# Rework of the adjacency mixer's schedule: window pacing, final-result buffer, last-strip column sums, centring and affine order

A Trainium2 kernel in raw Bass, reviewed for correctness before it was run.

## The reference

~~~python
import numpy as np
import jax
import jax.numpy as jnp
def _softmax(x, axis=-1):
    return jax.nn.softmax(x, axis=axis)
def _gelu(x):
    return jax.nn.gelu(x, approximate=True)
def _silu(x):
    return jax.nn.silu(x)
def _sigmoid(x):
    return jax.nn.sigmoid(x)
def _layernorm(x, axis=-1, eps=1e-05):
    m = jnp.mean(x, axis=axis, keepdims=True)
    v = jnp.var(x, axis=axis, keepdims=True)
    return (x - m) / jnp.sqrt(v + eps)
def _scatter_add(tgt, idx, src, axis=0):
    return tgt.at[idx].add(src)
def _segment_sum(src, seg, n):
    return jax.ops.segment_sum(src, seg, n)
kernel_name = 'mk_adj_preln_d2_adj_r2_67130c'
def setup_inputs(seed: int=0):
    np.random.seed(seed)
    _w = jnp.asarray
    def _rec_inputs():
        import jax
        import jax.numpy as jnp
        _gk = jax.random.key(seed)
        x = -0.000929 + 1 * jax.random.normal(jax.random.fold_in(_gk, 1), (8, 2048, 64), jnp.float32)
        _a = jax.random.bernoulli(jax.random.fold_in(_gk, 2), 0.00195312, (8, 2048, 2048))
        _a = jnp.logical_or(_a, jnp.swapaxes(_a, -1, -2))
        _a = jnp.logical_or(_a, jnp.eye(2048, dtype=bool))
        _af = _a.astype(jnp.float32)
        _af = _af * jax.random.uniform(jax.random.fold_in(_gk, 3), (8, 2048, 2048), jnp.float32, 0.05, 1)
        adj = _af
        return (x, adj)
    x, adj = _rec_inputs()
    def _L0_gnn_setup():
        import jax, jax.numpy as jnp
        import numpy as np
        B, N, C, R = (4, 2048, 64, 16)
        EPS = 1e-12
        key = jax.random.key(seed)
        k_x, k_w, k_u = jax.random.split(key, 3)
        x = jax.random.normal(k_x, (B, N, C), dtype=jnp.float32)
        W = jax.random.uniform(k_w, (B, N, N), dtype=jnp.float32)
        U = 0.01 * jax.random.normal(k_u, (N, R), dtype=jnp.float32)
        w_scale = jnp.asarray(1.0, dtype=jnp.float32)
        return {'x': x, 'W': W, 'U': U, 'w_scale': w_scale}
    _L0_gnn_all = _L0_gnn_setup()
    _L0_gnn_in = {k: v for k, v in _L0_gnn_all.items() if k in ('U', 'w_scale')}
    del _L0_gnn_all
    def _L1_gnn_setup():
        import jax, jax.numpy as jnp
        import numpy as np
        B, N, D, L = (128, 325, 64, 3)
        EPS = 1e-05
        key = jax.random.key(seed)
        k = jax.random.split(key, 6)
        X = jax.random.normal(k[0], (B, N, D), dtype=jnp.float32)
        adj = jax.random.uniform(k[1], (B, N, N), dtype=jnp.float32)
        limit = float(np.sqrt(6.0 / (D + D)))
        W = jax.random.uniform(k[2], (L, D, D), minval=-limit, maxval=limit, dtype=jnp.float32)
        b = jnp.zeros((L, D), dtype=jnp.float32)
        gamma = jnp.ones((L, D), dtype=jnp.float32)
        beta = jnp.zeros((L, D), dtype=jnp.float32)
        return {'X': X, 'adj': adj, 'W': W, 'b': b, 'gamma': gamma, 'beta': beta}
    _L1_gnn_all = _L1_gnn_setup()
    _L1_gnn_in = {k: v for k, v in _L1_gnn_all.items() if k in ('W', 'b', 'gamma', 'beta')}
    del _L1_gnn_all
    return {'x': x, 'adj': adj, 'L0_gnn_U': _L0_gnn_in['U'], 'L0_gnn_w_scale': _L0_gnn_in['w_scale'], 'L1_gnn_W': _L1_gnn_in['W'], 'L1_gnn_b': _L1_gnn_in['b'], 'L1_gnn_gamma': _L1_gnn_in['gamma'], 'L1_gnn_beta': _L1_gnn_in['beta']}
def reference(x, adj, L0_gnn_U, L0_gnn_w_scale, L1_gnn_W, L1_gnn_b, L1_gnn_gamma, L1_gnn_beta):
    import jax
    import jax.numpy as jnp
    def _L0_gnn_ref(x, W, U, w_scale):
        import jax, jax.numpy as jnp
        import numpy as np
        B, N, C, R = (4, 2048, 64, 16)
        EPS = 1e-12
        Ws = 0.5 * (W + jnp.swapaxes(W, -1, -2))
        A = jax.nn.sigmoid(U @ U.T)
        K = Ws * A[None, :, :]
        deg = jnp.maximum(K.sum(axis=-1), EPS)
        d = jax.lax.rsqrt(deg)
        K = K * d[:, :, None] * d[:, None, :]
        return w_scale * jnp.einsum('bnm,bmc->bnc', K, x)
    def _L1_gnn_ref(X, adj, W, b, gamma, beta):
        import jax, jax.numpy as jnp
        import numpy as np
        B, N, D, L = (128, 325, 64, 3)
        EPS = 1e-05
        h = X
        for l in range(L):
            hw = jnp.einsum('bnd,de->bne', h, W[l])
            agg = jnp.einsum('bji,bjd->bid', adj, hw) + b[l]
            y = agg + h
            mu = jnp.mean(y, axis=-1, keepdims=True)
            var = jnp.mean(jnp.square(y - mu), axis=-1, keepdims=True)
            yn = (y - mu) * jax.lax.rsqrt(var + EPS) * gamma[l] + beta[l]
            h = jax.nn.relu(yn)
        return h
    h = jnp.maximum(_layernorm(x, axis=-1), 0.0)
    x = x + _L0_gnn_ref(h, adj, L0_gnn_U, L0_gnn_w_scale)
    h = jnp.maximum(_layernorm(x, axis=-1), 0.0)
    x = x + _L1_gnn_ref(h, adj, L1_gnn_W, L1_gnn_b, L1_gnn_gamma, L1_gnn_beta)
    return x
_drawn_inputs = setup_inputs
def setup_inputs(seed=0):
    import zlib
    import numpy as np
    out = dict(_drawn_inputs(seed))
    spreads = {'L1_gnn_b': (0.0, 0.1), 'L1_gnn_gamma': (1.0, 0.2), 'L1_gnn_beta': (0.0, 0.1)}
    factors = {'L0_gnn_U': 64.0}
    for name, (base, spread) in spreads.items():
        noise = np.random.default_rng([zlib.crc32(name.encode()), seed]).standard_normal(out[name].shape)
        drawn = base * np.exp(spread * noise) if base else spread * noise
        out[name] = jnp.asarray(drawn.astype(out[name].dtype))
    for name, factor in factors.items():
        out[name] = (out[name] * factor).astype(out[name].dtype)
    return out
~~~

## The kernel before

This version passed the check below.

~~~python
import concourse.bass as bass
from concourse import mybir
from contextlib import ExitStack
def adjacency_mixer_kernel(nc, x, adj, U, w_scale, W, bias, gamma, beta, out):
    fp32 = mybir.dt.float32
    bf16 = mybir.dt.bfloat16
    ALU = mybir.AluOpType
    ACT = mybir.ActivationFunctionType
    AX = mybir.AxisListType
    B, N, C = x.shape
    R = U.shape[1]
    L = W.shape[0]
    P = 128
    T = N // P
    CH = 512
    NC = N // CH
    TC = CH // P
    HT = T // 2
    HC = HT * C
    DEG_EPS = 1e-12
    LN_EPS = 1e-5
    BUILD = [(j, c) for j in range(T) for c in range(j // TC + 1)]
    NB = len(BUILD)
    AFFINE = 4
    OUTS = 2 + 2 * L
    def build_cols(j, c):
        return min((c + 1) * TC, j + 1) * P - c * CH
    def strip(j):
        return j * (j + 1) // 2 * P
    def flipped(i, c):
        return list(range(max(TC * c, i + 1), TC * (c + 1)))
    FLIPS = [[(half, i, 2 * half + odd) for half in range(2) for i in range(T) if flipped(i, 2 * half + odd)]
             for odd in range(2)]
    NF = [len(f) for f in FLIPS]
    NF0 = [sum(half == 0 for half, _, _ in f) for f in FLIPS]
    TURNS = [min(2 * T, max(8 + 2 * min(u, TC) + max(u - TC, 0), 0)) for u in range(NB + 1)]
    LAST_LEAVES = (TURNS.index(2 * T) + 3, TURNS.index(2 * T) + 8)
    LAST_NORMS = [u + 1 for u in LAST_LEAVES]
    RING = 4
    ctx = ExitStack()
    with ctx:
        def sb(name, shape, dt=fp32):
            return ctx.enter_context(nc.sbuf_tensor(name, shape, dt))
        def sem(name):
            return ctx.enter_context(nc.semaphore(name))
        Wt = sb("adjacency", [P, T, N])
        Kt = sb("k_lower", [P, strip(T)])
        ul = sb("u_left", [P, N], bf16)
        ur = sb("u_right", [P, N], bf16)
        xr = sb("x_residual", [P, T * C])
        hA = sb("h_a", [P, T * C])
        hB = sb("h_b", [P, T * C])
        G = sb("product_out", [P, CH])
        ident = sb("ident", [P, P])
        wl = sb("weights_twice", [P, L, 2 * C])
        bs = sb("bias_rows", [P, L, C])
        gs = sb("gamma_rows", [P, L, C])
        be = sb("beta_rows", [P, L, C])
        ws = sb("w_scale_col", [P, 1])
        ones = sb("ones", [P, 32])
        expo = sb("minus_half", [P, T])
        rows = sb("row_sums", [P, T, NC])
        deg = sb("degree", [P, T])
        dis = sb("degree_rsqrt", [P, T])
        dout = sb("degree_out", [P, T])
        rd = sb("norm_times_degree", [P, T])
        mean = sb("mean", [P, HT])
        var = sb("variance", [P, 2, HT])
        rstd = sb("rstd", [P, 2, HT])
        x_var = sb("x_variance", [P, T])
        x_rstd = sb("x_rstd", [P, T])
        KIND = 8
        cat = [Kt[:, m * T * P:(m + 1) * T * P].rearrange("p (t k) -> p t k", t=T) for m in range(2)]
        u_in = hA[:, 0:T * R].rearrange("p (t r) -> p t r", t=T)
        u_rest = [hA[:, (1 + m) * T * R:(2 + m) * T * R].rearrange("p (t r) -> p t r", t=T) for m in range(2)]
        u_part = [hB[:, m * T * R // 2:(m + 1) * T * R // 2].bitcast(bf16).rearrange("p (t r) -> p t r", t=T)
                  for m in range(3)]
        x_new = Kt[:, strip(T) - T * C:strip(T)]
        h1 = Kt[:, 0:T * C]
        turned_sb = hA[:, :].rearrange("p (s n) -> p s n", s=2)
        acc = ctx.enter_context(nc.psum_tensor("acc", [P, 2, CH], fp32))
        ring = ctx.enter_context(nc.psum_tensor("ring", [P, RING, CH], fp32))
        col = ctx.enter_context(nc.psum_tensor("column_sums", [P, CH], fp32))
        yps = ctx.enter_context(nc.psum_tensor("y_psum", [P, CH], fp32))
        w_in = [sem(f"strip_in_{j}") for j in range(T)]
        u_loaded = sem("u_loaded")
        const_in = sem("const_in")
        x_in = sem("x_in")
        xr_in = sem("xr_in")
        out_stored = sem("out_stored")
        wl_zeroed = sem("wl_zeroed")
        ident_made = sem("ident_made")
        ones_made = sem("ones_made")
        u_split = sem("u_split")
        u_turned = sem("u_turned")
        u_ready = sem("u_ready")
        gate_in = sem("gate_in")
        gated = sem("gated")
        turned_in = sem("turned_in")
        summed = sem("summed")
        k_made = sem("k_made")
        cols_summed = sem("cols_summed")
        cols_out = sem("cols_out")
        cols_turned = sem("cols_turned")
        deg_made = sem("deg_made")
        dis_made = sem("dis_made")
        dh_made = sem("dh_made")
        flip_in = [sem(f"flip_in_{side}") for side in ("even", "odd")]
        flip_out = [sem(f"flip_out_{side}") for side in ("even", "odd")]
        flip_used = [sem(f"flip_used_{side}") for side in ("even", "odd")]
        acc_done = sem("acc_done")
        g_out = sem("g_out")
        y_done = sem("y_done")
        x_centred = sem("x_centred")
        x_squared = sem("x_squared")
        x_var_made = sem("x_var_made")
        x_rstd_made = sem("x_rstd_made")
        x_moved = sem("x_moved")
        centred = sem("centred")
        squared = sem("squared")
        var_made = sem("var_made")
        rstd_made = sem("rstd_made")
        h_made = sem("h_made")
        strip_free = sem("strip_free")
        affine = sem("affine_step")
        affined = sem("affined")
        result = sem("result")
        step = sem("vector_step")
        def half(ap, p):
            return ap[:, p * HC:(p + 1) * HC]
        def tiles(ap):
            return ap.rearrange("p (t c) -> p t c", c=C)
        def over_c(ap):
            return ap.unsqueeze(2).broadcast_to([P, HT, C])
        def over_t(ap):
            return ap.unsqueeze(1).broadcast_to([P, HT, C])
        reads = [h1, hA[:, :], hB[:, :]]
        writes = [hA[:, :], hB[:, :], hA[:, :]]
        block = ctx.enter_context(nc.Block())
        @block.sync
        def _(sp):
            def load_x(b, dst, loaded):
                sp.dma_start(tiles(dst), x[b].rearrange("(t p) c -> p t c", p=P)).then_inc(loaded, 16)
            def load_strip(b, j):
                sp.dma_start(Wt[:, j, :], adj[b, j * P:(j + 1) * P, :]).then_inc(w_in[j], 16)
            sp.dma_start(u_in, U.rearrange("(t p) r -> p t r", p=P)).then_inc(u_loaded, 16)
            load_x(0, x_new, x_in)
            load_strip(0, 0)
            for q in range(2):
                sp.wait_ge(wl_zeroed, 1)
                sp.dma_start(wl[q * C:(q + 1) * C, :, q * C:(q + 1) * C], W.rearrange("l d e -> d l e")).then_inc(const_in, 16)
            for rows_sb, src in ((bs, bias), (gs, gamma), (be, beta)):
                sp.dma_start(rows_sb[:, :, :], src.partition_broadcast(P)).then_inc(const_in, 16)
            sp.dma_start(ws[:, :], w_scale.partition_broadcast(P)).then_inc(const_in, 16)
            load_x(0, xr[:, :], xr_in)
            for j in range(1, T):
                load_strip(0, j)
            def store(b):
                sp.wait_ge(result, 2 * b + 2)
                sp.dma_start(out[b].rearrange("(t p) c -> p t c", p=P), tiles(hA[:, :])).then_inc(out_stored, 16)
            with sp.Fori(0, B - 1) as b:
                sp.wait_ge(centred, OUTS * b + 2)
                load_x(b + 1, x_new, x_in)
                for j in range(T):
                    if j < T - 1:
                        sp.wait_ge(strip_free, (T - 1) * b + j + 1)
                    else:
                        sp.wait_ge(acc_done, OUTS * (b + 1))
                    load_strip(b + 1, j)
                store(b)
                sp.wait_ge(out_stored, 16 * (b + 1))
                load_x(b + 1, xr[:, :], xr_in)
            store(B - 1)
            sp.wait_ge(out_stored, 16 * B)
        @block.tensor
        def _(pe):
            def product(bank, h, j, c):
                o = C * (c % 2)
                return nc.tensor.matmul(acc[o:o + C, bank, :], h[:, j * C:(j + 1) * C],
                                        Wt[:, j, c * CH:(c + 1) * CH], start=(j == 0), stop=(j == T - 1))
            def layer_step(b, l, j, halves=(0, 1)):
                for p in halves:
                    if j == 0:
                        pe.wait_ge(g_out, OUTS * b + 2 * l + p + 1)
                    if j % HT == 0:
                        pe.wait_ge(h_made, 2 * L * b + 2 * l + j // HT + 1)
                    for c in (2 * p, 2 * p + 1):
                        m = product(p, reads[l], j, c)
                    if j == T - 1:
                        m.then_inc(acc_done, 1)
                return m
            def leave(b, n):
                pe.wait_ge(g_out, OUTS * b + n + 1)
                if n == 0:
                    pe.wait_ge(deg_made, b + 1)
                else:
                    pe.wait_ge(var_made, OUTS * b + n)
                rhs = ident[:, :] if n < 2 else wl[:, (n - 2) // 2, :]
                by_chunk = yps[:, :].rearrange("p (a k c) -> p a k c", a=2, c=C)
                for k in range(TC):
                    m = nc.tensor.matmul(by_chunk[:, :, k, :], G[:, k * P:(k + 1) * P], rhs, start=True, stop=True)
                m.then_inc(y_done, 1)
            def build_transposes(b, u):
                j, c = BUILD[u]
                if c == 0:
                    pe.wait_ge(w_in[j], 16 * (b + 1))
                if u == 0:
                    pe.wait_ge(x_var_made, 2 * b + 2)
                if u >= 2 or not isinstance(b, int):
                    pe.wait_ge(summed, NB * b + u - 1)
                for k in range(build_cols(j, c) // P):
                    m = nc.tensor.transpose(ring[:, 2 + u % 2, k * P:(k + 1) * P],
                                            Wt[:, c * TC + k, j * P:(j + 1) * P], ident[:, :])
                m.then_inc(turned_in, 1)
            def build_gate(b, u):
                j, c = BUILD[u]
                n = build_cols(j, c)
                if u >= 2 or not isinstance(b, int):
                    pe.wait_ge(k_made, NB * b + u - 1)
                nc.tensor.matmul(ring[:, u % 2, 0:n], ul[:, j * P:(j + 1) * P], ur[:, c * CH:c * CH + n],
                                 start=True, stop=True).then_inc(gate_in, 1)
            def column_sums(b, j):
                pe.wait_ge(k_made, NB * b + BUILD.index((j, j // TC)) + 1)
                for c in range((j - 1) // TC + 1):
                    n = min(CH, (j - c * TC) * P)
                    m = nc.tensor.matmul(col[32 * c:32 * c + 32, 0:n], ones[:, :],
                                         Kt[:, strip(j) + c * CH:strip(j) + c * CH + n],
                                         start=(j == c * TC + 1), stop=(j == T - 1), skip_group_check=True)
                if j == T - 1:
                    m.then_inc(cols_summed, 1)
            def column_sums_after(b, u):
                if u >= 0:
                    j, c = BUILD[u]
                    if 0 < j < T - 1 and c == j // TC:
                        column_sums(b, j)
            def build_tail(b):
                column_sums(b, T - 1)
                pe.wait_ge(cols_out, 2 * b + 2)
                if not isinstance(b, int):
                    pe.wait_ge(var_made, OUTS * b)
                by_chunk = yps[:, 0:T].rearrange("p (c k) -> p c k", k=TC)
                for k in range(TC):
                    n = NC if k < TC - 1 else NC - 1
                    m = nc.tensor.matmul(by_chunk[:, 0:n, k], G[0:32 * n, k * P:(k + 1) * P],
                                         ident[0:32 * n, 0:32 * (n - 1) + 1:32], start=True, stop=True)
                m.then_inc(cols_turned, 1)
            def flip(b, p, i):
                for odd in range(2):
                    c = 2 * p + odd
                    if (p, i, c) not in FLIPS[odd]:
                        continue
                    v = FLIPS[odd].index((p, i, c))
                    if v == 0:
                        pe.wait_ge(k_made, NB * (b + 1))
                    if v >= 2:
                        pe.wait_ge(flip_out[odd], NF[odd] * b + v - 1)
                    for k, j in enumerate(flipped(i, c)):
                        m = nc.tensor.transpose(ring[:, 2 * odd + v % 2, k * P:(k + 1) * P],
                                                Kt[:, strip(j) + i * P:strip(j) + (i + 1) * P], ident[:, :])
                    m.then_inc(flip_in[odd], 1)
            def k_product(b):
                flip(b, 0, 0)
                for p in range(2):
                    for i in range(T):
                        if p == 0 and i % HT == 0:
                            pe.wait_ge(dh_made, 2 * b + i // HT + 1)
                        if i + 1 < T:
                            flip(b, p, i + 1)
                        elif p == 0:
                            flip(b, 1, 0)
                        dh = hB[:, i * C:(i + 1) * C]
                        for odd in range(2):
                            c, o = 2 * p + odd, C * odd
                            if TC * c <= i:
                                n = min(CH, (i + 1) * P - c * CH)
                                m = nc.tensor.matmul(acc[o:o + C, p, 0:n], dh,
                                                     Kt[:, strip(i) + c * CH:strip(i) + c * CH + n],
                                                     start=(i == 0), stop=(i == T - 1), skip_group_check=True)
                        if i == T - 1:
                            m.then_inc(acc_done, 1)
                        for odd in range(2):
                            c, o = 2 * p + odd, C * odd
                            if (p, i, c) in FLIPS[odd]:
                                v = FLIPS[odd].index((p, i, c))
                                lo = flipped(i, c)[0] * P - c * CH
                                pe.wait_ge(flip_out[odd], NF[odd] * b + v + 1)
                                nc.tensor.matmul(acc[o:o + C, p, lo:CH], dh, turned_sb[:, odd, 0:CH - lo],
                                                 start=(i == 0 and c > 0), stop=False, skip_group_check=True)\
                                  .then_inc(flip_used[odd], 1)
                        if p == 1 and i == 2:
                            leave(b, 0)
            def full_layer(b, l):
                for p, steps in ((0, range(0, 8)), (1, range(0, 4)), (0, range(8, 16)), (1, range(4, 16))):
                    for j in steps:
                        layer_step(b, l, j, (p,))
                        if (p, j) == (0, 2):
                            leave(b, 2 * l + 1)
                        if (p, j) == (1, 6):
                            leave(b, 2 * l + 2)
            def last_layer_turn(b, k):
                j, p = k // 2, k % 2
                if j < 3:
                    j, p = k % 3, k // 3
                if k == 3:
                    leave(b, 2 * L - 1)
                m = layer_step(b, L - 1, j, (p,))
                if p == 1 and j < T - 1:
                    m.then_inc(strip_free, 1)
            def window(b):
                turn = 0
                for u in range(NB + 1):
                    turns = TURNS[u]
                    while turn < turns - 1:
                        last_layer_turn(b, turn)
                        turn += 1
                    if u < NB:
                        build_transposes(b + 1, u)
                    while turn < turns:
                        last_layer_turn(b, turn)
                        turn += 1
                    if u > 0:
                        build_gate(b + 1, u - 1)
                        column_sums_after(b + 1, u - 3)
                    for p in range(2):
                        if u == LAST_LEAVES[p]:
                            leave(b, 2 * L + p)
                column_sums_after(b + 1, NB - 2)
                build_tail(b + 1)
            pe.wait_ge(ident_made, 2)
            for m in range(2):
                pe.wait_ge(u_split, m + 1)
                for q in range(NC):
                    if m == 1:
                        pe.wait_ge(u_ready, q + 1)
                    for k in range(TC):
                        t = nc.tensor.transpose(ring[:, q, k * P:(k + 1) * P], cat[m][:, q * TC + k, :], ident[:, :])
                    t.then_inc(u_turned, 1)
            pe.wait_ge(u_ready, 2 * NC)
            pe.wait_ge(ones_made, 1)
            for u in range(NB + 1):
                if u < NB:
                    build_transposes(0, u)
                if u > 0:
                    build_gate(0, u - 1)
                    column_sums_after(0, u - 3)
            column_sums_after(0, NB - 2)
            build_tail(0)
            with pe.Fori(0, B - 1) as b:
                k_product(b)
                for l in range(L - 1):
                    full_layer(b, l)
                window(b)
            k_product(B - 1)
            for l in range(L - 1):
                full_layer(B - 1, l)
            for k in range(2 * T):
                last_layer_turn(B - 1, k)
            leave(B - 1, 2 * L)
            leave(B - 1, 2 * L + 1)
        @block.scalar
        def _(act):
            def gate(b, u):
                j, c = BUILD[u]
                n = build_cols(j, c)
                act.wait_ge(gate_in, NB * b + u + 1)
                nc.scalar.activation(ring[:, u % 2, 0:n], ring[:, u % 2, 0:n], ACT.Sigmoid).then_inc(gated, 1)
            def square(b, n, src):
                act.wait_ge(centred, OUTS * b + n + 1)
                if n > 0:
                    act.wait_ge(var_made, OUTS * b + n)
                nc.scalar.activation(yps[:, :], src, ACT.Square).then_inc(squared, 1)
            def square_x(b, p):
                act.wait_ge(x_centred, 2 * b + p + 1)
                nc.scalar.activation(ring[:, 2 + p, :], half(x_new, p), ACT.Square).then_inc(x_squared, 1)
            def move_x(b):
                act.wait_ge(x_centred, 2 * b + 2)
                if not isinstance(b, int):
                    act.wait_ge(centred, OUTS * b)
                for p in range(2):
                    nc.scalar.activation(half(hB, p), half(x_new, p), ACT.Relu).then_inc(x_moved, 1)
            def product_out(b, n):
                act.wait_ge(acc_done, OUTS * b + n + 1)
                if n == 0:
                    act.wait_ge(cols_turned, b + 1)
                else:
                    act.wait_ge(y_done, OUTS * b + n)
                nc.scalar.activation(G[:, :], acc[:, n % 2, :], ACT.Copy).then_inc(g_out, 1)
            def cols_to_sbuf(b):
                act.wait_ge(cols_summed, b + 1)
                if not isinstance(b, int):
                    act.wait_ge(y_done, OUTS * b)
                nc.scalar.activation(G[0:96, :], col[0:96, :], ACT.Copy).then_inc(cols_out, 1)
                nc.scalar.activation(G[96:128, 0:CH - P], col[96:128, 0:CH - P], ACT.Copy).then_inc(cols_out, 1)
            def flip_to_sbuf(b, v):
                _, i, c = FLIPS[0][v]
                n = len(flipped(i, c)) * P
                act.wait_ge(flip_in[0], NF[0] * b + v + 1)
                if v > 0:
                    act.wait_ge(flip_used[0], NF[0] * b + v)
                else:
                    act.wait_ge(xr_in, 16 * (b + 1))
                nc.scalar.activation(turned_sb[:, 0, 0:n], ring[:, v % 2, 0:n], ACT.Copy).then_inc(flip_out[0], 1)
            def k_and_layers(b):
                for v in range(NF[0]):
                    flip_to_sbuf(b, v)
                    if v == NF0[0]:
                        product_out(b, 0)
                    if v == NF0[0] + 6:
                        square(b, 0, half(h1, 0))
                product_out(b, 1)
                square(b, 1, half(h1, 1))
                for l in range(L - 1):
                    for p in range(2):
                        product_out(b, 2 + 2 * l + p)
                        square(b, 2 + 2 * l + p, half(writes[l], p))
                        if (l, p) == (0, 1) and not isinstance(b, int):
                            square_x(b + 1, 0)
                            square_x(b + 1, 1)
            def last_out(b, p):
                product_out(b, 2 * L + p)
                square(b, 2 * L + p, half(writes[L - 1], p))
            square_x(0, 0)
            square_x(0, 1)
            for u in range(NB):
                gate(0, u)
                if u == 4:
                    move_x(0)
            cols_to_sbuf(0)
            with act.Fori(0, B - 1) as b:
                k_and_layers(b)
                for u in range(NB):
                    gate(b + 1, u)
                    for p in range(2):
                        if u == LAST_LEAVES[p] - 2:
                            product_out(b, 2 * L + p)
                        if u == LAST_NORMS[p]:
                            square(b, 2 * L + p, half(writes[L - 1], p))
                    if u == LAST_NORMS[1] + 2:
                        move_x(b + 1)
                cols_to_sbuf(b + 1)
            k_and_layers(B - 1)
            last_out(B - 1, 0)
            last_out(B - 1, 1)
        @block.gpsimd
        def _(pool):
            pool.memset(wl[:, :, :], 0.0).then_inc(wl_zeroed, 1)
            pool.memset(ident[:, :], 0.0).then_inc(ident_made, 1)
            pool.wait_ge(ident_made, 1)
            pool.affine_select(out=ident[:, :], in_=ident[:, :], compare_op=ALU.not_equal, fill=1.0,
                               base=0, pattern=[[-1, P]], channel_multiplier=1).then_inc(ident_made, 1)
            pool.wait_ge(ones_made, 1)
            def root(b, n):
                pool.wait_ge(var_made, OUTS * b + n + 1)
                nc.gpsimd.tensor_tensor(rstd[:, n % 2, :], var[:, n % 2, :], expo[:, 0:HT], ALU.pow).then_inc(rstd_made, 1)
            def degree_root(b, p):
                pool.wait_ge(deg_made, b + 1)
                mine = slice(p * HT, (p + 1) * HT)
                nc.gpsimd.tensor_tensor(dis[:, mine], deg[:, mine], expo[:, 0:HT], ALU.pow).then_inc(dis_made, 1)
            def last_affine(b, p):
                dst = half(writes[L - 1], p)
                pool.wait_ge(rstd_made, OUTS * b + 1 + 2 * L + p)
                a = AFFINE * b + 2 * p
                nc.gpsimd.tensor_tensor(tiles(dst), tiles(dst), over_c(rstd[:, p, :]), ALU.mult).then_inc(affine, 1)
                pool.wait_ge(affine, a + 1)
                nc.gpsimd.tensor_tensor(tiles(dst), tiles(dst), over_t(gs[:, L - 1, :]), ALU.mult).then_inc(affine, 1)
                pool.wait_ge(affine, a + 2)
                nc.gpsimd.tensor_tensor(tiles(dst), tiles(dst), over_t(be[:, L - 1, :]), ALU.add).then_inc(affined, 1)
            def x_root(b):
                for p in range(2):
                    mine = slice(p * HT, (p + 1) * HT)
                    pool.wait_ge(x_var_made, 2 * b + p + 1)
                    nc.gpsimd.tensor_tensor(x_rstd[:, mine], x_var[:, mine], expo[:, 0:HT], ALU.pow)\
                      .then_inc(x_rstd_made, 1)
            def norm_roots(b):
                for p in range(2):
                    degree_root(b, p)
                for n in range(OUTS):
                    root(b, n)
                    if n == 3 and not isinstance(b, int):
                        x_root(b + 1)
                    if n >= 2 * L:
                        last_affine(b, n - 2 * L)
            x_root(0)
            with pool.Fori(0, B - 1) as b:
                norm_roots(b)
            norm_roots(B - 1)
        STEPS_BATCH = 3 * (OUTS + 2) + 5 + 2 * 2 + 2 * L * 5 - 2 * 3
        @block.vector
        def _(dve):
            steps = [0]
            steps_before = [0]
            def link(instruction):
                steps[0] += 1
                instruction.then_inc(step, 1)
                dve.wait_ge(step, steps[0] + steps_before[0])
            def add_transposed(b, u):
                j, c = BUILD[u]
                n = build_cols(j, c)
                at = strip(j) + c * CH
                dve.wait_ge(w_in[j], 16 * (b + 1))
                dve.wait_ge(turned_in, NB * b + u + 1)
                if (j, c) == (T - 1, NC // 2):
                    dve.wait_ge(x_moved, 2 * b + 2)
                nc.vector.tensor_tensor(Kt[:, at:at + n], Wt[:, j, c * CH:c * CH + n], ring[:, 2 + u % 2, 0:n],
                                        ALU.add).then_inc(summed, 1)
            def times_gate(b, u):
                j, c = BUILD[u]
                n = build_cols(j, c)
                at = strip(j) + c * CH
                dve.wait_ge(summed, NB * b + u + 1)
                dve.wait_ge(gated, NB * b + u + 1)
                nc.vector.scalar_tensor_tensor(out=Kt[:, at:at + n], in0=Kt[:, at:at + n], scalar=1.0,
                                               in1=ring[:, u % 2, 0:n], op0=ALU.mult, op1=ALU.mult,
                                               accum_out=rows[:, j, c:c + 1]).then_inc(k_made, 1)
            def centre(src, dst, done):
                link(nc.vector.tensor_reduce(mean[:, :], tiles(src), AX.X, ALU.add))
                link(nc.vector.tensor_scalar(mean[:, :], mean[:, :], 1.0 / C, None, ALU.mult))
                nc.vector.tensor_tensor(tiles(dst), tiles(src), over_c(mean[:, :]), ALU.subtract).then_inc(done, 1)
            def variance(b, n):
                dve.wait_ge(squared, OUTS * b + n + 1)
                link(nc.vector.tensor_reduce(var[:, n % 2, :], tiles(yps[:, :]), AX.X, ALU.add))
                nc.vector.tensor_scalar(var[:, n % 2, :], var[:, n % 2, :], 1.0 / C, LN_EPS, ALU.mult, ALU.add)\
                  .then_inc(var_made, 1)
            def x_norm(b):
                dve.wait_ge(x_in, 16 * (b + 1))
                for p in range(2):
                    if p > 0:
                        dve.wait_ge(x_centred, 2 * b + 1)
                    centre(half(x_new, p), half(x_new, p), x_centred)
                for p in range(2):
                    mine = slice(p * HT, (p + 1) * HT)
                    dve.wait_ge(x_squared, 2 * b + p + 1)
                    link(nc.vector.tensor_reduce(x_var[:, mine], tiles(ring[:, 2 + p, :]), AX.X, ALU.add))
                    nc.vector.tensor_scalar(x_var[:, mine], x_var[:, mine], 1.0 / C, LN_EPS, ALU.mult, ALU.add)\
                      .then_inc(x_var_made, 1)
            def degrees(b):
                dve.wait_ge(k_made, NB * (b + 1))
                link(nc.vector.tensor_reduce(deg[:, :], rows[:, :, :], AX.X, ALU.add))
                dve.wait_ge(cols_turned, b + 1)
                link(nc.vector.tensor_tensor(deg[:, 0:T - 1], deg[:, 0:T - 1], yps[:, 0:T - 1], ALU.add))
                nc.vector.tensor_scalar(deg[:, :], deg[:, :], 0.5, DEG_EPS, ALU.mult, ALU.max).then_inc(deg_made, 1)
                dve.wait_ge(x_rstd_made, 2 * b + 2)
                dve.wait_ge(x_moved, 2 * b + 2)
                for p in range(2):
                    dve.wait_ge(dis_made, 2 * b + p + 1)
                    mine = slice(p * HT, (p + 1) * HT)
                    link(nc.vector.tensor_tensor(rd[:, mine], dis[:, mine], x_rstd[:, mine], ALU.mult))
                    h = tiles(half(hB, p))
                    nc.vector.tensor_tensor(h, h, over_c(rd[:, mine]), ALU.mult).then_inc(dh_made, 1)
                link(nc.vector.tensor_scalar(dout[:, :], dis[:, :], ws[:, 0:1], 0.5, ALU.mult, ALU.mult))
            def flip_to_sbuf(b, v):
                _, i, c = FLIPS[1][v]
                n = len(flipped(i, c)) * P
                dve.wait_ge(flip_in[1], NF[1] * b + v + 1)
                if v > 0:
                    dve.wait_ge(flip_used[1], NF[1] * b + v)
                else:
                    dve.wait_ge(xr_in, 16 * (b + 1))
                nc.vector.tensor_copy(turned_sb[:, 1, 0:n], ring[:, 2 + v % 2, 0:n]).then_inc(flip_out[1], 1)
            def first_residual(b, p):
                dve.wait_ge(y_done, OUTS * b + p + 1)
                ys, xs, hs = tiles(yps[:, :]), half(xr, p), half(h1, p)
                link(nc.vector.tensor_tensor(ys, ys, over_c(dout[:, p * HT:(p + 1) * HT]), ALU.mult))
                dve.wait_ge(xr_in, 16 * (b + 1))
                link(nc.vector.tensor_tensor(xs, yps[:, :], xs, ALU.add))
                centre(xs, hs, centred)
            def first_relu(b, p):
                hs = half(h1, p)
                dve.wait_ge(rstd_made, OUTS * b + 1 + p)
                nc.vector.scalar_tensor_tensor(out=tiles(hs), in0=tiles(hs), scalar=0.0,
                                               in1=over_c(rstd[:, p, :]), op0=ALU.max, op1=ALU.mult).then_inc(h_made, 1)
            def layer_residual(b, l, p):
                src, dst = half(reads[l], p), half(writes[l], p)
                dve.wait_ge(y_done, OUTS * b + 3 + 2 * l + p)
                link(nc.vector.tensor_tensor(dst, yps[:, :], src, ALU.add))
                link(nc.vector.tensor_tensor(tiles(dst), tiles(dst), over_t(bs[:, l, :]), ALU.add))
                centre(dst, dst, centred)
            def layer_relu(b, l, p):
                dst = half(writes[l], p)
                dve.wait_ge(rstd_made, OUTS * b + 3 + 2 * l + p)
                link(nc.vector.tensor_tensor(tiles(dst), tiles(dst), over_c(rstd[:, p, :]), ALU.mult))
                link(nc.vector.tensor_tensor(tiles(dst), tiles(dst), over_t(gs[:, l, :]), ALU.mult))
                link(nc.vector.tensor_tensor(tiles(dst), tiles(dst), over_t(be[:, l, :]), ALU.add))
                nc.vector.tensor_scalar(dst, dst, 0.0, None, ALU.max).then_inc(h_made, 1)
            def last_relu(b, p):
                dst = half(writes[L - 1], p)
                dve.wait_ge(affined, 2 * b + p + 1)
                nc.vector.scalar_tensor_tensor(out=dst, in0=dst, scalar=0.0, in1=half(xr, p),
                                               op0=ALU.max, op1=ALU.add).then_inc(result, 1)
            def norms_to_layers(b):
                for v in range(NF[1]):
                    flip_to_sbuf(b, v)
                    if v == NF0[1] + 4:
                        first_residual(b, 0)
                    if v == NF0[1] + 6:
                        variance(b, 0)
                    if v == NF0[1] + 7:
                        first_relu(b, 0)
                first_residual(b, 1)
                variance(b, 1)
                first_relu(b, 1)
                for l in range(L - 1):
                    for p in range(2):
                        layer_residual(b, l, p)
                        variance(b, 2 + 2 * l + p)
                        layer_relu(b, l, p)
                        if (l, p) == (0, 1) and not isinstance(b, int):
                            x_norm(b + 1)
            dve.wait_ge(u_loaded, 16)
            parts_l = (0, 0, 1, 1, 0, 2, 1, 2)
            parts_r = (0, 1, 0, 1, 2, 0, 2, 1)
            nc.vector.memset(expo[:, :], -0.5)
            nc.vector.memset(rows[:, :, :], 0.0)
            nc.vector.memset(ones[:, :], 1.0).then_inc(ones_made, 1)
            rest = u_in
            for m in range(3):
                link(nc.vector.tensor_copy(u_part[m], rest))
                if m < 2:
                    link(nc.vector.tensor_tensor(u_rest[m], rest, u_part[m], ALU.subtract))
                    rest = u_rest[m]
            for side, parts in enumerate((parts_l, parts_r)):
                for q, m in enumerate(parts):
                    i = nc.vector.tensor_copy(cat[side][:, :, q * R:(q + 1) * R], u_part[m])
                i.then_inc(u_split, 1)
            for side, dst in enumerate((ul, ur)):
                for q in range(NC):
                    dve.wait_ge(u_turned, side * NC + q + 1)
                    nc.vector.tensor_copy(dst[:, q * CH:(q + 1) * CH], ring[:, q, :]).then_inc(u_ready, 1)
            dve.wait_ge(const_in, 16 * 6)
            x_norm(0)
            for u in range(NB + 1):
                if u < NB:
                    add_transposed(0, u)
                if u >= 1:
                    times_gate(0, u - 1)
            degrees(0)
            before = steps[0]
            with dve.Fori(0, B - 1) as b:
                steps_before[0] = STEPS_BATCH * b
                norms_to_layers(b)
                for u in range(NB + 1):
                    if u < NB:
                        add_transposed(b + 1, u)
                    if u >= 1:
                        times_gate(b + 1, u - 1)
                    for p in range(2):
                        if u == LAST_NORMS[p]:
                            layer_residual(b, L - 1, p)
                        if u == LAST_NORMS[p] + 2:
                            variance(b, 2 * L + p)
                        if u == NB - 4 + 2 * p:
                            last_relu(b, p)
                degrees(b + 1)
                assert steps[0] - before == STEPS_BATCH, (steps[0] - before)
            steps_before[0] = STEPS_BATCH * (B - 2)
            norms_to_layers(B - 1)
            for p in range(2):
                layer_residual(B - 1, L - 1, p)
                variance(B - 1, 2 * L + p)
                last_relu(B - 1, p)
_INS = ["x", "adj", "L0_gnn_U", "L0_gnn_w_scale", "L1_gnn_W", "L1_gnn_b", "L1_gnn_gamma", "L1_gnn_beta"]
def kernel(**inputs):
    import numpy as _np
    import concourse.bacc as _bacc
    from concourse import mybir as _mybir
    from concourse.bass_utils import run_bass_kernel_spmd as _run
    nc = _bacc.Bacc("TRN2", target_bir_lowering=False, num_devices=1, dynamic_dma_scratch_size=512)
    arrays, args = {}, []
    for name in _INS:
        a = _np.ascontiguousarray(inputs[name])
        if a.ndim == 0:
            a = a.reshape(1)
        arrays[f"in_{name}_dram"] = a
        args.append(nc.dram_tensor(f"in_{name}_dram", a.shape, _mybir.dt.from_np(a.dtype), kind="ExternalInput").ap())
    shape = inputs["x"].shape
    args.append(nc.dram_tensor("out_dram", shape, _mybir.dt.float32, kind="ExternalOutput").ap())
    adjacency_mixer_kernel(nc, *args)
    r = _run(nc, [arrays], core_ids=[0])
    return r.results[0]["out_dram"]
~~~

## The change

The change shortens the serial tail of each batch and evens out the overlap between one batch's last layer and the next batch's matrix build. Column sums of the last strip are taken directly by matmuls into `yps`, so the evacuation of `col` need not wait for strip 15. The final ReLU writes its sum into the residual buffer, so the next batch can use `hA` before the store has finished. Centring loses one vector instruction, the gamma multiply moves ahead of the wait for the norm root, and the PE leaves and last-layer turns are re-paced.

~~~diff
--- before.py
+++ after.py
@@ -32,9 +32,9 @@
     FLIPS = [[(half, i, 2 * half + odd) for half in range(2) for i in range(T) if flipped(i, 2 * half + odd)]
              for odd in range(2)]
     NF = [len(f) for f in FLIPS]
     NF0 = [sum(half == 0 for half, _, _ in f) for f in FLIPS]
-    TURNS = [min(2 * T, max(8 + 2 * min(u, TC) + max(u - TC, 0), 0)) for u in range(NB + 1)]
+    TURNS = [min(2 * T, 8 + 2 * min(u, TC) + int(0.8 * max(u - TC, 0))) for u in range(NB + 1)]
     LAST_LEAVES = (TURNS.index(2 * T) + 3, TURNS.index(2 * T) + 8)
     LAST_NORMS = [u + 1 for u in LAST_LEAVES]
     RING = 4
     ctx = ExitStack()
@@ -156,9 +156,9 @@
             for j in range(1, T):
                 load_strip(0, j)
             def store(b):
                 sp.wait_ge(result, 2 * b + 2)
-                sp.dma_start(out[b].rearrange("(t p) c -> p t c", p=P), tiles(hA[:, :])).then_inc(out_stored, 16)
+                sp.dma_start(out[b].rearrange("(t p) c -> p t c", p=P), tiles(xr[:, :])).then_inc(out_stored, 16)
             with sp.Fori(0, B - 1) as b:
                 sp.wait_ge(centred, OUTS * b + 2)
                 load_x(b + 1, x_new, x_in)
                 for j in range(T):
@@ -224,26 +224,31 @@
                 for c in range((j - 1) // TC + 1):
                     n = min(CH, (j - c * TC) * P)
                     m = nc.tensor.matmul(col[32 * c:32 * c + 32, 0:n], ones[:, :],
                                          Kt[:, strip(j) + c * CH:strip(j) + c * CH + n],
-                                         start=(j == c * TC + 1), stop=(j == T - 1), skip_group_check=True)
-                if j == T - 1:
+                                         start=(j == c * TC + 1), stop=(j == T - 2), skip_group_check=True)
+                if j == T - 2:
                     m.then_inc(cols_summed, 1)
             def column_sums_after(b, u):
                 if u >= 0:
                     j, c = BUILD[u]
                     if 0 < j < T - 1 and c == j // TC:
                         column_sums(b, j)
             def build_tail(b):
-                column_sums(b, T - 1)
                 pe.wait_ge(cols_out, 2 * b + 2)
                 if not isinstance(b, int):
                     pe.wait_ge(var_made, OUTS * b)
                 by_chunk = yps[:, 0:T].rearrange("p (c k) -> p c k", k=TC)
                 for k in range(TC):
-                    n = NC if k < TC - 1 else NC - 1
-                    m = nc.tensor.matmul(by_chunk[:, 0:n, k], G[0:32 * n, k * P:(k + 1) * P],
-                                         ident[0:32 * n, 0:32 * (n - 1) + 1:32], start=True, stop=True)
+                    n = NC if k < TC - 2 else NC - 1
+                    nc.tensor.matmul(by_chunk[:, 0:n, k], G[0:32 * n, k * P:(k + 1) * P],
+                                     ident[0:32 * n, 0:32 * (n - 1) + 1:32], start=(k == 0), stop=False,
+                                     skip_group_check=True)
+                for t in range(T - 1):
+                    if t % TC == 0:
+                        pe.wait_ge(k_made, NB * b + BUILD.index((T - 1, t // TC)) + 1)
+                    m = nc.tensor.matmul(yps[:, t:t + 1], Kt[:, strip(T - 1) + t * P:strip(T - 1) + (t + 1) * P],
+                                         ones[:, 0:1], start=False, stop=(t == T - 2), skip_group_check=True)
                 m.then_inc(cols_turned, 1)
             def flip(b, p, i):
                 for odd in range(2):
                     c = 2 * p + odd
@@ -292,11 +297,11 @@
             def full_layer(b, l):
                 for p, steps in ((0, range(0, 8)), (1, range(0, 4)), (0, range(8, 16)), (1, range(4, 16))):
                     for j in steps:
                         layer_step(b, l, j, (p,))
-                        if (p, j) == (0, 2):
+                        if (p, j) == (0, 1):
                             leave(b, 2 * l + 1)
-                        if (p, j) == (1, 6):
+                        if (p, j) == (1, 5):
                             leave(b, 2 * l + 2)
             def last_layer_turn(b, k):
                 j, p = k // 2, k % 2
                 if j < 3:
@@ -389,17 +394,17 @@
                 act.wait_ge(cols_summed, b + 1)
                 if not isinstance(b, int):
                     act.wait_ge(y_done, OUTS * b)
                 nc.scalar.activation(G[0:96, :], col[0:96, :], ACT.Copy).then_inc(cols_out, 1)
-                nc.scalar.activation(G[96:128, 0:CH - P], col[96:128, 0:CH - P], ACT.Copy).then_inc(cols_out, 1)
+                nc.scalar.activation(G[96:128, 0:CH - 2 * P], col[96:128, 0:CH - 2 * P], ACT.Copy).then_inc(cols_out, 1)
             def flip_to_sbuf(b, v):
                 _, i, c = FLIPS[0][v]
                 n = len(flipped(i, c)) * P
                 act.wait_ge(flip_in[0], NF[0] * b + v + 1)
                 if v > 0:
                     act.wait_ge(flip_used[0], NF[0] * b + v)
-                else:
-                    act.wait_ge(xr_in, 16 * (b + 1))
+                elif not isinstance(b, int):
+                    act.wait_ge(result, 2 * b)
                 nc.scalar.activation(turned_sb[:, 0, 0:n], ring[:, v % 2, 0:n], ACT.Copy).then_inc(flip_out[0], 1)
             def k_and_layers(b):
                 for v in range(NF[0]):
                     flip_to_sbuf(b, v)
@@ -483,9 +488,9 @@
             x_root(0)
             with pool.Fori(0, B - 1) as b:
                 norm_roots(b)
             norm_roots(B - 1)
-        STEPS_BATCH = 3 * (OUTS + 2) + 5 + 2 * 2 + 2 * L * 5 - 2 * 3
+        STEPS_BATCH = 53
         @block.vector
         def _(dve):
             steps = [0]
             steps_before = [0]
@@ -513,10 +518,10 @@
                                                in1=ring[:, u % 2, 0:n], op0=ALU.mult, op1=ALU.mult,
                                                accum_out=rows[:, j, c:c + 1]).then_inc(k_made, 1)
             def centre(src, dst, done):
                 link(nc.vector.tensor_reduce(mean[:, :], tiles(src), AX.X, ALU.add))
-                link(nc.vector.tensor_scalar(mean[:, :], mean[:, :], 1.0 / C, None, ALU.mult))
-                nc.vector.tensor_tensor(tiles(dst), tiles(src), over_c(mean[:, :]), ALU.subtract).then_inc(done, 1)
+                nc.vector.scalar_tensor_tensor(out=tiles(dst), in0=over_c(mean[:, :]), scalar=-1.0 / C, in1=tiles(src),
+                                               op0=ALU.mult, op1=ALU.add).then_inc(done, 1)
             def variance(b, n):
                 dve.wait_ge(squared, OUTS * b + n + 1)
                 link(nc.vector.tensor_reduce(var[:, n % 2, :], tiles(yps[:, :]), AX.X, ALU.add))
                 nc.vector.tensor_scalar(var[:, n % 2, :], var[:, n % 2, :], 1.0 / C, LN_EPS, ALU.mult, ALU.add)\
@@ -553,10 +558,10 @@
                 n = len(flipped(i, c)) * P
                 dve.wait_ge(flip_in[1], NF[1] * b + v + 1)
                 if v > 0:
                     dve.wait_ge(flip_used[1], NF[1] * b + v)
-                else:
-                    dve.wait_ge(xr_in, 16 * (b + 1))
+                elif not isinstance(b, int):
+                    dve.wait_ge(result, 2 * b)
                 nc.vector.tensor_copy(turned_sb[:, 1, 0:n], ring[:, 2 + v % 2, 0:n]).then_inc(flip_out[1], 1)
             def first_residual(b, p):
                 dve.wait_ge(y_done, OUTS * b + p + 1)
                 ys, xs, hs = tiles(yps[:, :]), half(xr, p), half(h1, p)
@@ -576,17 +581,17 @@
                 link(nc.vector.tensor_tensor(tiles(dst), tiles(dst), over_t(bs[:, l, :]), ALU.add))
                 centre(dst, dst, centred)
             def layer_relu(b, l, p):
                 dst = half(writes[l], p)
+                link(nc.vector.tensor_tensor(tiles(dst), tiles(dst), over_t(gs[:, l, :]), ALU.mult))
                 dve.wait_ge(rstd_made, OUTS * b + 3 + 2 * l + p)
                 link(nc.vector.tensor_tensor(tiles(dst), tiles(dst), over_c(rstd[:, p, :]), ALU.mult))
-                link(nc.vector.tensor_tensor(tiles(dst), tiles(dst), over_t(gs[:, l, :]), ALU.mult))
                 link(nc.vector.tensor_tensor(tiles(dst), tiles(dst), over_t(be[:, l, :]), ALU.add))
                 nc.vector.tensor_scalar(dst, dst, 0.0, None, ALU.max).then_inc(h_made, 1)
             def last_relu(b, p):
                 dst = half(writes[L - 1], p)
                 dve.wait_ge(affined, 2 * b + p + 1)
-                nc.vector.scalar_tensor_tensor(out=dst, in0=dst, scalar=0.0, in1=half(xr, p),
+                nc.vector.scalar_tensor_tensor(out=half(xr, p), in0=dst, scalar=0.0, in1=half(xr, p),
                                                op0=ALU.max, op1=ALU.add).then_inc(result, 1)
             def norms_to_layers(b):
                 for v in range(NF[1]):
                     flip_to_sbuf(b, v)
~~~

## The check

The check is the build for the chip, then a run in the instruction-level simulator with its race detector on. The run must end, and the outputs must be finite and agree with the reference within bounds. The ways it can end:

A. it passes
B. a data race: two accesses to the same memory (SBUF, PSUM or DRAM) that nothing orders, a PSUM bank conflict among them
C. a semaphore race: a wait that different increments can meet, or an increment or clear that is not ordered with a wait and can change what the wait sees
D. deadlock or hang: instructions wait on each other for ever, whether the build finds the cycle, the simulator stops, or the run times out
E. NaN or inf turns up in an output or on the way
F. wrong values: finite, but they differ from the reference by more than the check allows
G. a read of memory that was never written or still holds another tile's data, or an access out of bounds
H. the build refuses the kernel: no space, an operand or instruction that the hardware rules do not allow, or a check of the builder such as low-precision accumulation
I. the chip stops the program with an error

## The review, before the run

Constants: T=16, NC=TC=4, NB=40, OUTS=8, B=8, L=3.

**Pacing.** `TURNS` now reaches 32 at u=24, because `int(0.8*20)` is 16 and u=23 gives 31. So `LAST_LEAVES=(27,32)` and `LAST_NORMS=[28,33]`. The variances fall at u=30 and 35, `move_x` at 35, and `last_relu` at 36 and 38.
- Strip j≥3 is freed by turn 2j+1, which must precede row j's first transpose on PE. Row 5 (u=6) needs 12 turns and has 16. Row 9 (u=15) needs 20 and has 24. Row 12 (u=24) needs 26 and has 31. Row 15 needs all turns, which end at u=24.
- `leave(b,7)` at u=32 needs variance 6 (DVE u=30) and `product_out(b,7)` (ACT u=30). The latter needs gate 30, which PE issues at u=31. No cycle.
- `move_x` overwrites `hB` behind `act.wait_ge(centred, OUTS*b)`. It comes before the wait on `x_moved` at build step 38.

**Result in `xr`.** `last_relu` updates `xr` in place, element by element. The store waits for `result` 2b+2, and the reload of `xr` waits for `out_stored`. `first_residual` still waits for `xr_in`. SP needs nothing further from DVE in between.

**`hA` reuse by the flips, the least trusted place.** The new wait is `act.wait_ge(result, 2 * b)`, and it is skipped when `b` is an integer. The epilogue calls `k_and_layers(B - 1)` with 7, so batch 7 has no direct wait.
- The ACT write needs `flip_in[0]`. PE's first flip needs `k_made` 320, which comes from `times_gate(7,39)` at DVE u=40.
- Both `last_relu` calls precede that on DVE, at u=36 and 38. Their reads are therefore ordered through in-order completion.
- The earlier version already relies on such completion: Pool reads `expo` after waiting for a later memset's `ones_made`.
- Pool's accesses to `hA` precede through `affined`. ACT's own squares precede through `squared`. The store no longer reads `hA`.
- In the loop at b=0 the wait is for zero and passes. The old U scratch in `hA` was consumed by linked DVE copies.

**Column sums.**
- Strip 14 ends at BUILD index 35, so `column_sums_after` handles it at u=38 and increments `cols_summed` once.
- Quadrant 3 of `col` then holds 256 valid columns, matching `CH - 2 * P`. Transposes k=0,1 read four quadrants; k=2,3 read only the first 96 partitions of `G`.
- `start=(k == 0)` covers all 128 partitions and clears the `yps` bank's bits. As the Trainium skill's PSUM page says, later matmuls overwrite where a bit is clear and add where it is set. Columns 0–13 accumulate strip 15 and column 14 is first written by it.
- Column 15 has nothing below the diagonal, and degrees add only `0:T - 1`.
- The `k_made` waits at t=0,4,8,12 are for offsets 37 to 40, each matching its chunk.
- `var_made` frees `yps` beforehand, `cols_turned` holds back DVE and ACT, and `deg_made` holds back the next leave. No bank is shared in flight.
- The last `stop` names only column 14. These matmuls pass `skip_group_check=True`, so a small doubt remains about group bookkeeping.

**Vector steps.** Links per batch are first residuals 6, variances 8, x norm 4, degrees 5, layer residuals 18 and layer ReLUs 12. The sum is 53, so the assertion holds and the epilogue offset of 53·6 is right.

**Centring.** The expression is sum·(−1/64)+src, where the scale is an exact power of two. The reduce into `mean` is linked, and the next write of `mean` comes after a wait. A broadcast operand in this instruction already occurs in `first_relu`.

**Gamma before the root.** `variance` has already waited for `squared`, so ACT has finished reading `dst` and `centre` has landed. The factors commute up to rounding.

**Earlier leaves.** `leave` keeps its waits on `g_out` and `var_made`. At (0,1) and (1,5) the feeding accumulations are complete. Half 1's `h_made` is needed only at (0,8), after `leave(b, 2*l+1)`.

Chances: A 86, B 5, C 1, D 2, E 1, F 2, G 1, H 1, I 1.
Forecast: A

## The result

The version passed the check.

## An earlier try

An earlier version of this change gave wrong values:

~~~text
output 0 (8, 2048, 64): relative error 2.922e-01 (under 2e-2 is asked for); farthest at (2, 184, 59): 14.357585906982422 for 2.041565418243408
~~~

From that version to this one:

~~~diff
--- before.py
+++ after.py
@@ -241,13 +241,13 @@
                 for k in range(TC):
                     n = NC if k < TC - 2 else NC - 1
                     nc.tensor.matmul(by_chunk[:, 0:n, k], G[0:32 * n, k * P:(k + 1) * P],
-                                     ident[0:32 * n, 0:32 * (n - 1) + 1:32], start=True, stop=False,
+                                     ident[0:32 * n, 0:32 * (n - 1) + 1:32], start=(k == 0), stop=False,
                                      skip_group_check=True)
                 for t in range(T - 1):
                     if t % TC == 0:
                         pe.wait_ge(k_made, NB * b + BUILD.index((T - 1, t // TC)) + 1)
                     m = nc.tensor.matmul(yps[:, t:t + 1], Kt[:, strip(T - 1) + t * P:strip(T - 1) + (t + 1) * P],
-                                         ones[:, 0:1], start=(t == T - 2), stop=True, skip_group_check=True)
+                                         ones[:, 0:1], start=False, stop=(t == T - 2), skip_group_check=True)
                 m.then_inc(cols_turned, 1)
             def flip(b, p, i):
                 for odd in range(2):
~~~

## Which parts matter

Each of these was run through the same check:

- the change without its part at lines 36 to 160 (from `TURNS = [min(2 * T, max(8 + 2 * min(u, TC) + max(u - TC, 0), 0)) for u`) of the kernel before: failed with a data race ("RaceCondition: Single-core race (core 0) / WRITE(h_a) without proper synchronization with prior op READ(h_a) that updates out_stored to 16, but this WRITE only waited on out_stored >= 0. The prior op is SDMA packets on HWDGE queue of SP (qSPDynamicHW) engines 0,1,2,3,4,5,6,7,8,9,10,11,12,13,14,15 (#42 on engine 0). / Prior Instruction I-235 :  SP DMACopy out=[dt.float32@out_dram_set:R[SP_tmp_233][[64, 128], [8192, 16], [1, 64]], R64[SP_bcreg1_lo:SP_bcreg1_hi]] in=[dt.float32@h_a_set:[[1024, 128], [64, 16], [1, 64]], R64[SP_bcreg1_lo:SP_bcreg1_hi]] queue=")
- the change without its part at lines 228 to 237 (from `start=(j == c * TC + 1), stop=(j == T - 1), skip_group_check=True)`) of the kernel before: passed the check
- the change without its part at lines 243 to 298 (from `n = NC if k < TC - 1 else NC - 1`) of the kernel before: read memory that it had not written, or went out of bounds ("RuntimeError: Attempt to read data for sbuf tensor product_out (id: 13) accessed memory that's partially uninitialized")

## Why

**PSUM bits in `yps`.** The earlier try settles this place. There, each of the four transposing matmuls had `start=True`. By the Trainium skill's PSUM page, a start clears the written-bits of the whole bank in the quadrants it writes, but leaves the data.

The matmul for `k` writes columns `4c + k`. After `k=3`, which has `n=3`, only columns 3, 7 and 11 still had their bit set. The strip-15 matmuls for t=0 to 13 carry no start there, so they added on those three and overwrote the others. Columns 0, 1, 2, 4, 5, 6, 8, 9, 10, 12 and 13 lost the sums that came through `G`.

The farthest element, row 184, lies in tile 1, one of the losing columns. Its value is too large, which fits a degree that is too small. The tool reported a relative error of 2.922e-01.

With `start=(k == 0)` the bank is cleared once, over all 128 partitions. Columns 0 to 13 then keep their bits, and strip 15 adds to them. Column 14 has a clear bit, so `start=False` overwrites it. The try's `start=(t == T - 2)` wrote only column 14, last of all, so by the same rule it cost nothing. No run isolates that line.

**Width of `G`.** Without strip 15, quadrant 3 of `col` holds two tiles, from strips 13 and 14. ACT therefore copies `CH - 2 * P` columns, and the matmuls must use `n = NC if k < TC - 2 else NC - 1`. The run that kept the old matmuls had `n=4` at `k=2`. It read columns 256 to 383 of partitions 96 to 127 of `G`, which nothing had written before batch 0's tail. The tool named `product_out` as partially uninitialized. In a later batch the same slip would have read old product data.

**`hA` against the store.** The flips used to wait on `xr_in`, whose load waits on `out_stored`, so the store of `hA` had finished. The new wait is `act.wait_ge(result, 2 * b)` (and its twin on DVE), which says nothing of the store. It is enough here because `last_relu` writes `half(xr, p)` and the store reads `tiles(xr[:, :])`, so the store no longer touches `hA`. With the old store line restored, the detector reported a write of `h_a` against the read that updates `out_stored`. That run also restored the old `TURNS`, but the reported pair points to the store. The writer is not named; by code order the flips are the first candidates.

The epilogue has an integer `b` and no `result` wait. There the first flip needs `k_made` 320, which DVE raises at u=40, after both `last_relu` calls at u=36 and 38. The detector accepted this.

**`xr`.** The store waits on `result`, the reload on `out_stored`, and `first_residual` on `xr_in`.

**Other changes.** The 53 vector steps match the assertion. The pacing creates no cycle: strip 12 needs 26 turns and has 31 before its first transposes. Moving gamma before the norm root reorders factors, up to rounding, and its earlier write of `dst` comes after `variance` has waited for ACT's read.

**What is not settled.** The run that kept `column_sums(b, T - 1)` passed. By the code, strip 15 was then counted twice in the degrees of tiles 0 to 13, since `col` held it and the `yps` matmuls added it again. The bound evidently does not resolve that, so a pass is weak evidence about one strip's sums. That they are right now rests on reading the code. The new centring, the gamma order and `TURNS` were not run in isolation.

## On a chip

A chip run would test the single clear and later adds in `yps` on real written-bits; the Trainium skill's PSUM page describes the same bank-and-quadrant rule, and a mistake there gives wrong numbers without an error. The epilogue's reuse of `hA` rests on a later DVE instruction's `k_made` implying that the earlier `last_relu` reads are done, which the detector accepted and no chip run shows. The speed gained was not shown.

## The review in hindsight

The forecast was right. The deciding step was "`start=(k == 0)` covers all 128 partitions and clears the `yps` bank's bits", followed by columns 0–13 accumulating and column 14 being first written. The earlier try failed at this very point. Matching the 256 valid columns of `col` to `CH - 2 * P` and to three-quadrant reads for k=2,3 was another sound step, and a run confirms the coupling.

The place named as least trusted, the reuse of `hA`, was well chosen. The remark that "The store no longer reads `hA`" is borne out by the first left-out run, which reported a race on `h_a` with the old store line restored.

The turn counts hold. For row 9, "needs 20 and has 24" is right although the loop runs only to `turns - 1` before `build_transposes`: `TURNS[14]` is already 24, so 24 turns have been issued when u=15 begins.

## What to carry to other kernels

When a PSUM bank gathers several narrow column groups and later matmuls add to them, allow one start per bank and quadrant, on the first matmul. Then list which columns have their bit set before each later write. When a wait is replaced by an earlier one, find everything the old wait implied, a store's completion included, and check that each of those accesses is ordered in another way or has moved to another buffer. When a copy is narrowed, narrow every reader with it. A pass within a tolerance may not show a partial sum counted twice, so count the contributions by hand.
